# Four stacked graph-convolution layers with residual and layer normalisation

A Trainium2 kernel in raw Bass, and a series of changes to it. Each change is traced through the code, then its result is given.

Each of four passes multiplies the node features by the adjacency matrix, as 16 chunks of 512 columns with 16 groups of four tiles per chunk. The sync engine streams the groups through four slots of `a_raw`. Pass 0 multiplies `xa` by `a_raw` directly while the vector and scalar engines gather row and column sums; passes 1 to 3 split both operands into high and low float32r parts and add three products per tile in PSUM. While one chunk accumulates, the epilogue of the chunk before it (scale, weight, bias, residual, layer normalisation) runs between its groups. Counting semaphores order all of this, including the reuse of the bytes of `xa` and `rowacc` by `x_hi` and `a_lo` once pass 0 has finished with them.

## The inputs

The reference program's inputs, by name, type and shape:

~~~text
x: float32 [8192, 128]
adj: float32 [8192, 8192]
L0_gnn_t: float32 [1]
L0_gnn_alpha: float32 [1]
L0_gnn_W: float32 [128, 128]
L0_gnn_b: float32 [128]
L2_gnn_W: float32 [128, 128]
L2_gnn_b: float32 [128]
L3_gnn_kernel: float32 [128, 128]
L3_gnn_bias: float32 [128]
L3_gnn_beta: float32 [8192]
~~~

## The kernel

This version passes the check below.

~~~python
import concourse.bass as bass
from concourse import mybir
from contextlib import ExitStack
P = 128
N = 8192
D = 128
TILES = N // P
CHUNK = 512
CHUNKS = N // CHUNK
SUB = CHUNK // P
GT = 4
GROUPS = TILES // GT
GW = GT * CHUNK
PASSES = 4
PG = CHUNKS * GROUPS
RAW = 4
HI = 4
LO = 2
EPS_LN = 1e-5
EPS_DEG = 1e-8
FMAX = 3.4028234663852886e38
def build(nc, x_in, at_in, an_in, alpha_in, w0t_in, b0_in, w2t_in, b2_in, k3_in, b3_in, beta_in, ident_in, out):
    f32, f32r = mybir.dt.float32, mybir.dt.float32r
    ALU, ACT, AX = mybir.AluOpType, mybir.ActivationFunctionType, mybir.AxisListType
    ctx = ExitStack()
    with ctx:
        def sb(name, shape, dt=f32, stack=ctx):
            return stack.enter_context(nc.sbuf_tensor(name, shape, dt))
        def pb(name, shape):
            return ctx.enter_context(nc.psum_tensor(name, shape, f32))
        def sem(name):
            return ctx.enter_context(nc.semaphore(name))
        only_pass0 = ExitStack()
        xa = sb("xa", [P, TILES, D], stack=only_pass0)
        rowacc = sb("rowacc", [P, GW], stack=only_pass0)
        only_pass0.close()
        x_hi = sb("x_hi", [P, TILES, D], f32r)
        a_lo = sb("a_lo", [P, LO, GW], f32r)
        x_lo = sb("x_lo", [P, TILES, D], f32r)
        x = sb("x", [P, TILES, D])
        a_raw = sb("a_raw", [P, RAW, GW])
        a_hi = sb("a_hi", [P, HI, GW], f32r)
        rowfold = sb("rowfold", [P, CHUNK])
        agg = sb("agg", [P, CHUNK])
        t = sb("t", [P, SUB, D])
        own = sb("own", [P, SUB, D])
        w = {0: sb("w0", [P, D]), 2: sb("w2", [P, D]), 3: sb("w3", [P, D])}
        ident = sb("ident", [P, P])
        bias = {0: sb("b0", [P, SUB, D]), 2: sb("b2", [P, SUB, D]), 3: sb("b3", [P, SUB, D])}
        colpart = sb("colpart", [P, TILES, CHUNKS])
        rowsum = sb("rowsum", [P, TILES])
        beta = sb("beta", [P, TILES])
        inv = {p: sb(f"inv{p}", [P, TILES]) for p in range(PASSES)}
        tab = sb("tab", [P, TILES])
        tab2 = sb("tab2", [P, TILES])
        alpha = sb("alpha", [P, 1])
        rest = sb("rest", [P, 1])
        ones = sb("ones", [P, 1])
        deg = sb("deg", [P, SUB])
        degsafe = sb("degsafe", [P, SUB])
        degrec = sb("degrec", [P, SUB])
        total = sb("total", [P, SUB])
        negmean = sb("negmean", [P, SUB])
        sumsq = sb("sumsq", [P, SUB])
        var = sb("var", [P, SUB])
        rstd = sb("rstd", [P, SUB])
        minus_half = sb("minus_half", [P, TILES])
        squared = sb("squared", [P, SUB, D])
        acc = [pb("acc0", [P, CHUNK]), pb("acc1", [P, CHUNK])]
        z = pb("z", [P, SUB, D])
        rs = pb("rs", [P, CHUNK])
        junk = pb("junk", [P, GT, CHUNK])
        consts_in = sem("consts_in")
        x_in_q = [sem(f"x_in{q}") for q in range(4)]
        const_set = sem("const_set")
        xa_ready = sem("xa_ready")
        half_set = sem("half_set")
        raw_full = [sem(f"raw_full{s}") for s in range(RAW)]
        hi_ready = sem("hi_ready")
        lo_ready = sem("lo_ready")
        pe_done = sem("pe_done")
        row_added = sem("row_added")
        col_added = sem("col_added")
        halved = sem("halved")
        fold_ready = sem("fold_ready")
        rs_ready = sem("rs_ready")
        rs_copied = sem("rs_copied")
        deg_step = sem("deg_step")
        inv0_ready = sem("inv0_ready")
        tab_step = sem("tab_step")
        tabs_ready = sem("tabs_ready")
        dis_ready = sem("dis_ready")
        own_ready = sem("own_ready")
        own_used = sem("own_used")
        acc_copied = sem("acc_copied")
        z_ready = sem("z_ready")
        z_scaled = sem("z_scaled")
        biased = sem("biased")
        t_ready = sem("t_ready")
        total_ready = sem("total_ready")
        mean_ready = sem("mean_ready")
        sq_ready = sem("sq_ready")
        var_ready = sem("var_ready")
        rstd_ready = sem("rstd_ready")
        x_ready = sem("x_ready")
        xhi_ready = sem("xhi_ready")
        xlo_ready = sem("xlo_ready")
        out_done = sem("out_done")
        block = ctx.enter_context(nc.Block())
        def chunk_loop(eng, p, body):
            body(p, 0, 0, 0, True, False)
            body(p, 1, SUB, 1, False, False)
            with eng.Fori(1, CHUNKS // 2 - 1) as i:
                body(p, i * 2, i * (2 * SUB), 0, False, False)
                body(p, i * 2 + 1, i * (2 * SUB) + SUB, 1, False, False)
            body(p, CHUNKS - 2, TILES - 2 * SUB, 0, False, False)
            body(p, CHUNKS - 1, TILES - SUB, 1, False, True)
        def n_biased(p, c):
            return c + 1 + CHUNKS * {0: 0, 2: 1, 3: 2}[p]
        def n_own(p, c):
            return c + 1 + CHUNKS * {0: 0, 3: 1}[p]
        def raw_wait(p, c, g):
            return c * (16 * GROUPS // RAW) + 16 * (p * PG // RAW + g // RAW + 1)
        @block.sync
        def _(sp):
            for dst, src in ((alpha, alpha_in.partition_broadcast(P)), (ident, ident_in), (w[0], w0t_in), (w[2], w2t_in),
                             (w[3], k3_in), (beta, beta_in)):
                sp.dma_start(dst[:, :], src).then_inc(consts_in, 16)
            for p, src in ((0, b0_in), (2, b2_in), (3, b3_in)):
                for s in range(SUB):
                    sp.dma_start(bias[p][:, s, :], src.partition_broadcast(P)).then_inc(consts_in, 16)
            q = TILES // 4
            for k in range(4):
                sp.dma_start(x[:, k * q:(k + 1) * q, :], x_in[:, k * q:(k + 1) * q, :]).then_inc(x_in_q[k], 16)
            def load(src, g, s):
                sp.dma_start(a_raw[:, s, :], src[bass.ds(g, 1), :, :].rearrange("a p n -> (a p) n")).then_inc(raw_full[s], 16)
            def registers_first(g, *counts):
                sp.lower_val(g * (P * GW) * 4)
                for count in counts:
                    sp.lower_val(count)
            for s in range(RAW):
                load(at_in, s, s)
            with sp.Fori(1, PG // RAW) as i:
                for s in range(RAW):
                    used = i * RAW + (s - RAW + 1)
                    tiles_used = i * (RAW * GT) + (s - RAW + 1) * GT
                    registers_first(i * RAW + s, used, tiles_used)
                    sp.wait_ge(pe_done, used)
                    sp.wait_ge(row_added, used)
                    sp.wait_ge(col_added, tiles_used)
                    load(at_in, i * RAW + s, s)
            for s in range(RAW):
                sp.wait_ge(pe_done, PG + s - RAW + 1)
                sp.wait_ge(row_added, PG + s - RAW + 1)
                sp.wait_ge(col_added, (PG + s - RAW + 1) * GT)
                load(an_in, s, s)
            for p, src in ((1, an_in), (2, at_in), (3, at_in)):
                with sp.Fori(1 if p == 1 else 0, PG // RAW) as i:
                    for s in range(RAW):
                        used = i * RAW + ((p - 1) * PG + s - RAW + 1)
                        registers_first(i * RAW + s, used)
                        sp.wait_ge(lo_ready, used)
                        load(src, i * RAW + s, s)
        @block.tensor
        def _(pe):
            pe.wait_ge(consts_in, 16 * 18)
            pe.wait_ge(const_set, 2)
            def messages(p, n, par):
                pe.wait_ge(acc_copied, n)
                if not isinstance(n, int) or n > 1:
                    pe.wait_ge(z_scaled, n - 1)
                for s in range(SUB):
                    part = agg[:, s * P:(s + 1) * P]
                    if p == 1:
                        last = nc.tensor.transpose(z[:, s, :], part, ident[:, :])
                    else:
                        last = nc.tensor.matmul(z[:, s, :], part, w[p][:, :], start=True, stop=True)
                last.then_inc(z_ready, 1)
            def row_sums(n):
                pe.wait_ge(fold_ready, n)
                if not isinstance(n, int) or n > 1:
                    pe.wait_ge(rs_copied, n - 1)
                for s in range(SUB):
                    last = nc.tensor.matmul(rs[:, s:s + 1], rowfold[:, s * P:(s + 1) * P], ones[:, :], start=True, stop=True)
                last.then_inc(rs_ready, 1)
            def body(p, c, tile0, par, first, last_chunk):
                n = c + p * CHUNKS
                if not (p == 0 and first) and not (p == 0 and par == 1 and isinstance(c, int) and c == 1):
                    pe.wait_ge(acc_copied, n - 1)
                for g in range(GROUPS):
                    if g == 2 and not (p == 0 and first):
                        before = p - 1 if first else p
                        if before == 0:
                            row_sums(n)
                        messages(before, n, 1 - par)
                    if g == 12 and p in (0, 3):
                        pe.wait_ge(own_ready, n_own(p, c))
                        for s in range(SUB):
                            last = nc.tensor.matmul(acc[par][:, s * P:(s + 1) * P], own[:, s, :], ident[:, :], start=False, stop=False)
                        last.then_inc(own_used, 1)
                    G = (p * PG + g) if p else g
                    if p == 0:
                        if first and g % (GROUPS // 4) == 0:
                            pe.wait_ge(xa_ready, g // (GROUPS // 4) + 1)
                        pe.wait_ge(raw_full[g % RAW], raw_wait(p, c, g))
                        for k in range(GT):
                            last = nc.tensor.matmul(acc[par][:, :], xa[:, g * GT + k, :], a_raw[:, g % RAW, k * CHUNK:(k + 1) * CHUNK],
                                                    start=(g == 0 and k == 0), stop=(g == GROUPS - 1 and k == GT - 1))
                    else:
                        if first:
                            pe.wait_ge(xhi_ready, (p - 1) * GROUPS + g + 1)
                            pe.wait_ge(xlo_ready, (p - 1) * GROUPS + g + 1)
                        pe.wait_ge(hi_ready, c * GROUPS + ((p - 1) * PG + g + 1))
                        for k in range(GT):
                            mov = a_hi[:, g % HI, k * CHUNK:(k + 1) * CHUNK]
                            nc.tensor.matmul(acc[par][:, :], x_hi[:, g * GT + k, :], mov, start=(g == 0 and k == 0), stop=False)
                            nc.tensor.matmul(acc[par][:, :], x_lo[:, g * GT + k, :], mov, start=False, stop=False)
                        pe.wait_ge(lo_ready, c * GROUPS + ((p - 1) * PG + g + 1))
                        for k in range(GT):
                            last = nc.tensor.matmul(acc[par][:, :], x_hi[:, g * GT + k, :], a_lo[:, g % LO, k * CHUNK:(k + 1) * CHUNK],
                                                    start=False, stop=(g == GROUPS - 1 and k == GT - 1))
                    last.then_inc(pe_done, 1)
            for p in range(PASSES):
                chunk_loop(pe, p, body)
            messages(PASSES - 1, PASSES * CHUNKS, 1)
        @block.scalar
        def _(act):
            def copy_acc(n, par):
                act.wait_ge(pe_done, n * GROUPS)
                if not isinstance(n, int) or n > 1:
                    act.wait_ge(z_ready, n - 1)
                nc.scalar.activation(agg[:, :], acc[par][:, :], ACT.Copy).then_inc(acc_copied, 1)
            def scale_z(p, n, tile0):
                act.wait_ge(z_ready, n)
                if p == 0:
                    act.wait_ge(inv0_ready, n)
                if not isinstance(n, int) or n > 1:
                    act.wait_ge(x_ready, n - 1)
                for s in range(SUB):
                    last = nc.scalar.activation(t[:, s, :], z[:, s, :], ACT.Copy, scale=inv[p][:, bass.ds(tile0 + s, 1)])
                last.then_inc(z_scaled, 1)
            def squares(n):
                act.wait_ge(mean_ready, n)
                if not isinstance(n, int) or n > 1:
                    act.wait_ge(var_ready, n - 1)
                    act.wait_ge(sq_ready, n - 1)
                for s in range(SUB):
                    last = nc.scalar.activation(squared[:, s, :], t[:, s, :], ACT.Square, bias=negmean[:, s:s + 1],
                                                accum_out=sumsq[:, s:s + 1])
                last.then_inc(sq_ready, 1)
            def x_high(p, q):
                act.wait_ge(pe_done, p * PG + (CHUNKS - 1) * GROUPS + q + 1)
                act.wait_ge(x_ready, p * CHUNKS + q + 1)
                if p == 1:
                    for s in range(SUB):
                        k = q * SUB + s
                        last = nc.scalar.activation(x_hi[:, k, :], x[:, k, :], ACT.Copy, scale=inv[2][:, k:k + 1])
                else:
                    last = nc.scalar.activation(x_hi[:, q * SUB:(q + 1) * SUB, :], x[:, q * SUB:(q + 1) * SUB, :], ACT.Copy)
                last.then_inc(xhi_ready, 1)
            def store(n, tile0):
                act.wait_ge(x_ready, n)
                act.dma_start(out[:, bass.ds(tile0, SUB), :], x[:, bass.ds(tile0, SUB), :]).then_inc(out_done, 16)
            def epilogue(p, n, tile0, par, g):
                if g == 3:
                    copy_acc(n, par)
                if g == 6:
                    scale_z(p, n, tile0)
                if g == 8:
                    squares(n)
                if g == 13 and p == PASSES - 1:
                    store(n, tile0)
            def body(p, c, tile0, par, first, last_chunk):
                n = c + p * CHUNKS
                for g in range(GROUPS):
                    if not (p == 0 and first):
                        before = p - 1 if first else p
                        epilogue(before, n, TILES - SUB if first else tile0 - SUB, 1 - par, g)
                    if last_chunk and p < PASSES - 1 and g >= 4:
                        x_high(p, g - 4)
                    if first and p > 0 and g < 3:
                        x_high(p - 1, GROUPS - 4 + g)
                    if first and p > 0 and g == 13:
                        x_high(p - 1, GROUPS - 1)
                    act.wait_ge(raw_full[g % RAW], raw_wait(p, c, g))
                    if p == 0:
                        for k in range(GT):
                            tile = g * GT + k
                            if not (first and g == 0):
                                act.wait_ge(col_added, c * TILES + (tile - GT + 1))
                            nc.scalar.activation(junk[:, k, :], a_raw[:, g % RAW, k * CHUNK:(k + 1) * CHUNK], ACT.Copy,
                                                 accum_out=colpart[:, tile, bass.ds(c, 1)]).then_inc(col_added, 1)
                    else:
                        if not (p == 1 and first and g < HI):
                            act.wait_ge(pe_done, c * GROUPS + (p * PG + g - HI + 1))
                        nc.scalar.activation(a_hi[:, g % HI, :], a_raw[:, g % RAW, :], ACT.Copy).then_inc(hi_ready, 1)
            act.wait_ge(consts_in, 16 * 18)
            for p in range(PASSES):
                chunk_loop(act, p, body)
            for g in range(GROUPS):
                epilogue(PASSES - 1, PASSES * CHUNKS, TILES - SUB, 1, g)
            act.wait_ge(out_done, 16 * CHUNKS)
        @block.gpsimd
        def _(pool):
            nc.gpsimd.memset(minus_half[:, :], -0.5).then_inc(half_set, 1)
            pool.wait_ge(half_set, 1)
            def inv_std(n):
                pool.wait_ge(var_ready, n)
                nc.gpsimd.tensor_tensor(rstd[:, :], var[:, :], minus_half[:, 0:SUB], ALU.pow).then_inc(rstd_ready, 1)
            with pool.Fori(1, CHUNKS + 1) as n:
                inv_std(n)
            pool.wait_ge(tabs_ready, 1)
            nc.gpsimd.tensor_tensor(inv[2][:, :], tab2[:, :], minus_half[:, :], ALU.pow).then_inc(dis_ready, 1)
            with pool.Fori(CHUNKS + 1, PASSES * CHUNKS + 1) as n:
                inv_std(n)
        @block.vector
        def _(dve):
            nc.vector.memset(ones[:, :], 1.0).then_inc(const_set, 1)
            dve.wait_ge(consts_in, 16 * 18)
            nc.vector.tensor_scalar(rest[:, :], alpha[:, :], -1.0, 1.0, ALU.mult, ALU.add).then_inc(const_set, 1)
            q = TILES // 4
            for k in range(4):
                dve.wait_ge(x_in_q[k], 16)
                nc.vector.tensor_scalar(xa[:, k * q:(k + 1) * q, :], x[:, k * q:(k + 1) * q, :], alpha[:, :], None, ALU.mult).then_inc(xa_ready, 1)
            dve.wait_ge(const_set, 2)
            def degrees(n, tile0):
                dve.wait_ge(rs_ready, n)
                nc.vector.tensor_copy(rowsum[:, bass.ds(tile0, SUB)], rs[:, 0:SUB])
                nc.vector.tensor_scalar(deg[:, :], rs[:, 0:SUB], alpha[:, :], rest[:, :], ALU.mult, ALU.add).then_inc(rs_copied, 1)
                dve.wait_ge(rs_copied, n)
                nc.vector.scalar_tensor_tensor(degsafe[:, :], deg[:, :], 0.0, deg[:, :], ALU.is_equal, ALU.add).then_inc(deg_step, 1)
                dve.wait_ge(deg_step, n * 2 - 1)
                nc.vector.reciprocal(degrec[:, :], degsafe[:, :]).then_inc(deg_step, 1)
                dve.wait_ge(deg_step, n * 2)
                nc.vector.scalar_tensor_tensor(inv[0][:, bass.ds(tile0, SUB)], deg[:, :], 0.0, degrec[:, :], ALU.not_equal, ALU.mult).then_inc(inv0_ready, 1)
            def tables():
                dve.wait_ge(col_added, PG * GT)
                dve.wait_ge(rs_copied, CHUNKS)
                nc.vector.tensor_reduce(tab[:, :], colpart[:, :, :], AX.X, ALU.add).then_inc(tab_step, 1)
                dve.wait_ge(tab_step, 1)
                nc.vector.reciprocal(inv[1][:, :], tab[:, :]).then_inc(tab_step, 1)
                dve.wait_ge(tab_step, 2)
                nc.vector.tensor_scalar(tab[:, :], inv[1][:, :], FMAX, -FMAX, ALU.min, ALU.max).then_inc(tab_step, 1)
                dve.wait_ge(tab_step, 3)
                nc.vector.scalar_tensor_tensor(tab2[:, :], tab[:, :], FMAX, tab[:, :], ALU.is_lt, ALU.mult).then_inc(tab_step, 1)
                dve.wait_ge(tab_step, 4)
                nc.vector.scalar_tensor_tensor(inv[1][:, :], tab2[:, :], -FMAX, tab2[:, :], ALU.is_gt, ALU.mult).then_inc(tab_step, 1)
                nc.vector.tensor_tensor(tab[:, :], rowsum[:, :], beta[:, :], ALU.add).then_inc(tab_step, 1)
                dve.wait_ge(tab_step, 6)
                nc.vector.reciprocal(inv[3][:, :], tab[:, :]).then_inc(tab_step, 1)
                nc.vector.tensor_scalar(tab2[:, :], rowsum[:, :], EPS_DEG, None, ALU.add).then_inc(tab_step, 1)
                dve.wait_ge(tab_step, 8)
                nc.vector.tensor_copy(tab[:, 0:1], tab[:, 0:1]).then_inc(tabs_ready, 1)
            def add_message(p, n, c, tile0):
                xt = x[:, bass.ds(tile0, SUB), :]
                dve.wait_ge(z_scaled, n)
                if p == 1:
                    nc.vector.tensor_tensor(t[:, :, :], t[:, :, :], xt, ALU.add).then_inc(t_ready, 1)
                else:
                    nc.vector.tensor_tensor(t[:, :, :], t[:, :, :], bias[p][:, :, :], ALU.add).then_inc(biased, 1)
                    dve.wait_ge(biased, n_biased(p, c))
                    if p == 0:
                        nc.vector.scalar_tensor_tensor(t[:, :, :], t[:, :, :], 0.0, xt, ALU.max, ALU.add).then_inc(t_ready, 1)
                    else:
                        nc.vector.tensor_tensor(t[:, :, :], t[:, :, :], xt, ALU.add).then_inc(t_ready, 1)
                dve.wait_ge(t_ready, n)
                nc.vector.tensor_reduce(total[:, :], t[:, :, :], AX.X, ALU.add).then_inc(total_ready, 1)
                dve.wait_ge(total_ready, n)
                nc.vector.tensor_scalar(negmean[:, :], total[:, :], -1.0 / D, None, ALU.mult).then_inc(mean_ready, 1)
            def variance(n):
                dve.wait_ge(sq_ready, n)
                nc.vector.tensor_scalar(var[:, :], sumsq[:, :], 1.0 / D, EPS_LN, ALU.mult, ALU.add).then_inc(var_ready, 1)
            def normalise(n, tile0):
                dve.wait_ge(rstd_ready, n)
                for s in range(SUB):
                    last = nc.vector.tensor_scalar(x[:, bass.ds(tile0 + s, 1), :], t[:, s, :], negmean[:, s:s + 1], rstd[:, s:s + 1],
                                                   ALU.add, ALU.mult)
                last.then_inc(x_ready, 1)
            def own_share(p, c, tile0):
                m = n_own(p, c)
                if not isinstance(m, int) or m > 1:
                    dve.wait_ge(own_used, m - 1)
                if p == 0:
                    last = nc.vector.tensor_scalar(own[:, :, :], x[:, bass.ds(tile0, SUB), :], rest[:, :], None, ALU.mult)
                else:
                    for s in range(SUB):
                        last = nc.vector.tensor_scalar(own[:, s, :], x[:, bass.ds(tile0 + s, 1), :], beta[:, bass.ds(tile0 + s, 1)], None, ALU.mult)
                last.then_inc(own_ready, 1)
            def x_low(p, k0):
                dve.wait_ge(xhi_ready, p * CHUNKS + k0 + 1)
                if p == 1:
                    for s in range(SUB):
                        k = k0 * SUB + s
                        last = nc.vector.scalar_tensor_tensor(x_lo[:, k, :], x[:, k, :], inv[2][:, k:k + 1], x_hi[:, k, :].bitcast(f32),
                                                              ALU.mult, ALU.subtract)
                else:
                    r = slice(k0 * SUB, (k0 + 1) * SUB)
                    last = nc.vector.tensor_tensor(x_lo[:, r, :], x[:, r, :], x_hi[:, r, :].bitcast(f32), ALU.subtract)
                last.then_inc(xlo_ready, 1)
            def epilogue(p, n, c, tile0, g):
                if g == 4 and p == 0:
                    degrees(n, tile0)
                if g == 7:
                    add_message(p, n, c, tile0)
                if g == 9:
                    variance(n)
                if g == 10:
                    normalise(n, tile0)
            def body(p, c, tile0, par, first, last_chunk):
                n = c + p * CHUNKS
                for g in range(GROUPS):
                    if not (p == 0 and first):
                        if first:
                            epilogue(p - 1, n, CHUNKS - 1, TILES - SUB, g)
                        else:
                            epilogue(p, n, c - 1, tile0 - SUB, g)
                    if g == 5 and p in (0, 3):
                        own_share(p, c, tile0)
                    if p == 1 and first and g == 12:
                        tables()
                    if last_chunk and p < PASSES - 1 and g >= 4:
                        x_low(p, g - 4)
                    if first and p > 0 and g < 3:
                        x_low(p - 1, GROUPS - 4 + g)
                    if first and p > 0 and g == 13:
                        x_low(p - 1, GROUPS - 1)
                    if p == 0:
                        dve.wait_ge(raw_full[g % RAW], raw_wait(p, c, g))
                        if not (first and g == 0):
                            dve.wait_ge(row_added, c * GROUPS + g)
                        if g == 0:
                            if not first:
                                dve.wait_ge(fold_ready, c)
                            nc.vector.tensor_copy(rowacc[:, :], a_raw[:, g % RAW, :]).then_inc(row_added, 1)
                        else:
                            nc.vector.tensor_tensor(rowacc[:, :], rowacc[:, :], a_raw[:, g % RAW, :], ALU.add).then_inc(row_added, 1)
                    else:
                        if p == 1 and first and g == 0:
                            dve.wait_ge(fold_ready, CHUNKS)
                        dve.wait_ge(hi_ready, c * GROUPS + ((p - 1) * PG + g + 1))
                        if not (p == 1 and first and g < LO):
                            dve.wait_ge(pe_done, c * GROUPS + (p * PG + g - LO + 1))
                        nc.vector.tensor_tensor(a_lo[:, g % LO, :], a_raw[:, g % RAW, :], a_hi[:, g % HI, :].bitcast(f32), ALU.subtract).then_inc(lo_ready, 1)
                if p == 0:
                    dve.wait_ge(row_added, (c + 1) * GROUPS)
                    nc.vector.tensor_tensor(rowacc[:, 0:GW // 2], rowacc[:, 0:GW // 2], rowacc[:, GW // 2:GW], ALU.add).then_inc(halved, 1)
                    dve.wait_ge(halved, c + 1)
                    if not first:
                        dve.wait_ge(rs_ready, c)
                    nc.vector.tensor_tensor(rowfold[:, :], rowacc[:, 0:CHUNK], rowacc[:, CHUNK:2 * CHUNK], ALU.add).then_inc(fold_ready, 1)
            for p in range(PASSES):
                chunk_loop(dve, p, body)
            for g in range(GROUPS):
                epilogue(PASSES - 1, PASSES * CHUNKS, CHUNKS - 1, TILES - SUB, g)
def kernel(x, adj, L0_gnn_t, L0_gnn_alpha, L0_gnn_W, L0_gnn_b, L2_gnn_W, L2_gnn_b, L3_gnn_kernel, L3_gnn_bias, L3_gnn_beta):
    import numpy as np
    import concourse.bacc as bacc
    from concourse.bass_utils import run_bass_kernel_spmd
    def stream(m):
        m = m.reshape(GROUPS, GT, P, CHUNKS, CHUNK).transpose(3, 0, 2, 1, 4)
        return np.ascontiguousarray(m).reshape(PG, P, GW)
    def rows_on_partitions(v):
        return np.ascontiguousarray(v.reshape(TILES, P, -1).transpose(1, 0, 2))
    adj = np.asarray(adj)
    arrays = {
        "x_in": rows_on_partitions(np.asarray(x)),
        "at_in": stream(adj.T),
        "an_in": stream(adj),
        "alpha_in": np.ascontiguousarray(L0_gnn_alpha),
        "w0t_in": np.ascontiguousarray(np.asarray(L0_gnn_W).T),
        "b0_in": np.ascontiguousarray(L0_gnn_b),
        "w2t_in": np.ascontiguousarray(np.asarray(L2_gnn_W).T),
        "b2_in": np.ascontiguousarray(L2_gnn_b),
        "k3_in": np.ascontiguousarray(L3_gnn_kernel),
        "b3_in": np.ascontiguousarray(L3_gnn_bias),
        "beta_in": rows_on_partitions(np.asarray(L3_gnn_beta)).reshape(P, TILES),
        "ident_in": np.eye(P, dtype=np.float32),
    }
    nc = bacc.Bacc("TRN2", target_bir_lowering=False, num_devices=1)
    ins = [nc.dram_tensor(k, v.shape, mybir.dt.from_np(v.dtype), kind="ExternalInput").ap() for k, v in arrays.items()]
    out = nc.dram_tensor("out", (P, TILES, D), mybir.dt.float32, kind="ExternalOutput").ap()
    build(nc, *ins, out)
    r = run_bass_kernel_spmd(nc, [arrays], core_ids=[0])
    return np.ascontiguousarray(np.asarray(r.results[0]["out"]).transpose(1, 0, 2)).reshape(N, D)
~~~

## The check

Each version is built for the chip and then run in the instruction-level simulator with its race detector on. The run must end, and the outputs must be finite and agree with the reference within bounds. A version can fail by a data race (a PSUM bank conflict among them), a semaphore race, a deadlock, NaN or inf, wrong values, a read of memory that it has not written, or a refusal by the build. The simulator fills memory that was never written with NaN and refuses most reads of bytes that still belong to an earlier tile.

## Change 1, to the kernel above

~~~diff
--- before.py
+++ after.py
@@ -134,20 +134,13 @@
                 sp.dma_start(x[:, k * q:(k + 1) * q, :], x_in[:, k * q:(k + 1) * q, :]).then_inc(x_in_q[k], 16)
             def load(src, g, s):
                 sp.dma_start(a_raw[:, s, :], src[bass.ds(g, 1), :, :].rearrange("a p n -> (a p) n")).then_inc(raw_full[s], 16)
-            def registers_first(g, *counts):
-                sp.lower_val(g * (P * GW) * 4)
-                for count in counts:
-                    sp.lower_val(count)
             for s in range(RAW):
                 load(at_in, s, s)
             with sp.Fori(1, PG // RAW) as i:
                 for s in range(RAW):
-                    used = i * RAW + (s - RAW + 1)
-                    tiles_used = i * (RAW * GT) + (s - RAW + 1) * GT
-                    registers_first(i * RAW + s, used, tiles_used)
-                    sp.wait_ge(pe_done, used)
-                    sp.wait_ge(row_added, used)
-                    sp.wait_ge(col_added, tiles_used)
+                    sp.wait_ge(pe_done, i * RAW + (s - RAW + 1))
+                    sp.wait_ge(row_added, i * RAW + (s - RAW + 1))
+                    sp.wait_ge(col_added, i * (RAW * GT) + (s - RAW + 1) * GT)
                     load(at_in, i * RAW + s, s)
             for s in range(RAW):
                 sp.wait_ge(pe_done, PG + s - RAW + 1)
@@ -157,9 +150,7 @@
             for p, src in ((1, an_in), (2, at_in), (3, at_in)):
                 with sp.Fori(1 if p == 1 else 0, PG // RAW) as i:
                     for s in range(RAW):
-                        used = i * RAW + ((p - 1) * PG + s - RAW + 1)
-                        registers_first(i * RAW + s, used)
-                        sp.wait_ge(lo_ready, used)
+                        sp.wait_ge(lo_ready, i * RAW + ((p - 1) * PG + s - RAW + 1))
                         load(src, i * RAW + s, s)
         @block.tensor
         def _(pe):
@@ -435,8 +426,6 @@
                         else:
                             nc.vector.tensor_tensor(rowacc[:, :], rowacc[:, :], a_raw[:, g % RAW, :], ALU.add).then_inc(row_added, 1)
                     else:
-                        if p == 1 and first and g == 0:
-                            dve.wait_ge(fold_ready, CHUNKS)
                         dve.wait_ge(hi_ready, c * GROUPS + ((p - 1) * PG + g + 1))
                         if not (p == 1 and first and g < LO):
                             dve.wait_ge(pe_done, c * GROUPS + (p * PG + g - LO + 1))
~~~

The change removes the helper `registers_first`, writing the sync engine's wait counts inline, and drops the vector engine's wait on `fold_ready` before the first write of `a_lo`. Two things are to be checked: whether the first `a_lo` write is ordered after the last read of `rowacc`, whose bytes it takes, and whether every inline wait count and `load` address has the right value when used.

`rowacc` is allocated right after `xa` and released with `only_pass0`; `x_hi` has `xa`'s size, so `a_lo[:, 0, :]` takes exactly `rowacc`'s bytes. The last reader of `rowacc` is the addition into `rowfold` ending chunk 15 of pass 0, which raises `fold_ready` to 16. The first writer is the subtraction into `a_lo` at pass 1, group 0. Before it the vector engine waits for `xhi_ready` 13 in `x_low` and for `hi_ready` 1. Behind those stand `pe_done` 253, `x_ready` 13 and `raw_full[0]`, none of which needs the sixteenth fold. The engine's own last covering wait is `halved` 16, passed before the fold. The write races with that read. Both stand in one in-order queue, with `x_low`'s subtraction between them, but no semaphore wait orders them, and the race detector asks for one.

`registers_first` only calls `sp.lower_val` and returns nothing. Inline, `i * RAW + (s - RAW + 1)` is still the slot's previous group plus one, and `col_added` is four times that. The `load` index `i * RAW + s` ends at 255 of 256. This place holds; the race remains.

Verdict: it fails with a data race.

Result: the version failed with a data race.

~~~text
RaceCondition: Single-core race (core 0)
WRITE(a_lo) without proper synchronization with prior op READ(rowacc) which is DVE instruction #532, but this WRITE is only synchronized with DVE instructions through #531.
Prior Instruction I-10054 : DVE TensorTensor wait:S[rs_ready]>=15 out=[dt.float32@rowfold_set:[[512, 128], [1, 512]]] in=[dt.float32@rowacc_set:[[2048, 128], [1, 512]], dt.float32@rowacc_set+512:[[2048, 128], [1, 512]]] op=AluOpType.add  update:S[fold_ready]++1
Current Instruction I-10058 : DVE TensorTensor wait:S[hi_ready]>=1 out=[dt.float32r@a_lo_set:[[4096, 128], [1, 2048]]] in=[dt.float32@a_raw_set:[[8192, 128], [1, 2048]], dt.float32@a_hi_set:[[8192, 128], [1, 2048]]] op=AluOpType.subtract  update:S[lo_ready]++1
~~~

## Change 2, to the kernel above

~~~diff
--- before.py
+++ after.py
@@ -32,6 +32,7 @@
             return ctx.enter_context(nc.semaphore(name))
         only_pass0 = ExitStack()
         xa = sb("xa", [P, TILES, D], stack=only_pass0)
+        sb("lo_of_pass0", [P, GW], stack=only_pass0)
         rowacc = sb("rowacc", [P, GW], stack=only_pass0)
         only_pass0.close()
         x_hi = sb("x_hi", [P, TILES, D], f32r)
~~~

The change allocates an unused tensor, `lo_of_pass0`, between `xa` and `rowacc` in `only_pass0`, which moves `rowacc` up by one `GW`-wide row. Two things are to be checked: whether the moved `rowacc` shares bytes only with `a_lo` and stays clear of `x_lo`, and whether the wait on `fold_ready` precedes the first write to the `a_lo` slot now lying over `rowacc`.

`xa` takes 64 * 128 * 4 bytes, 32 KiB per partition, and each `GW` row of 2048 floats takes 8 KiB. Counted from the start of `xa`, `lo_of_pass0` covers 32 to 40 KiB and `rowacc` 40 to 48 KiB. After `only_pass0.close()`, `x_hi` covers 0 to 32 KiB, `a_lo` 32 to 48 KiB and `x_lo` starts at 48 KiB. So `rowacc` is exactly `a_lo[:, 1, :]`. The `x_low` writes in pass 0's last chunk, made while `rowacc` is still in use, begin where `rowacc` ends.

The last access to `rowacc` is the addition into `rowfold` of chunk 15; it waits for `halved` 16 and raises `fold_ready` to 16. The vector engine waits for `fold_ready` at `CHUNKS`, 16, before pass 1's group 0 subtraction. Slot 1 is first written at group 1, later in the same stream, so that wait precedes it. Slot 0 now lies over `lo_of_pass0`, which nothing reads or writes. The tensor engine reads each slot only after `lo_ready` shows it fully written.

Verdict: it passes the check.

Result: the version passed the check.

## Change 3, on top of change 2

~~~diff
--- before.py
+++ after.py
@@ -16,6 +16,7 @@
 RAW = 4
 HI = 4
 LO = 2
+SPLIT0 = 4
 EPS_LN = 1e-5
 EPS_DEG = 1e-8
 FMAX = 3.4028234663852886e38
@@ -75,6 +76,7 @@
         x_in_q = [sem(f"x_in{q}") for q in range(4)]
         const_set = sem("const_set")
         xa_ready = sem("xa_ready")
+        xa_hi_ready = sem("xa_hi_ready")
         half_set = sem("half_set")
         raw_full = [sem(f"raw_full{s}") for s in range(RAW)]
         hi_ready = sem("hi_ready")
@@ -120,6 +122,14 @@
             return c + 1 + CHUNKS * {0: 0, 2: 1, 3: 2}[p]
         def n_own(p, c):
             return c + 1 + CHUNKS * {0: 0, 3: 1}[p]
+        def split(p, g):
+            return p > 0 or g % SPLIT0 == SPLIT0 - 1
+        def n_split(p, c, g):
+            if p == 0:
+                return c * (GROUPS // SPLIT0) + (g // SPLIT0 + 1)
+            return c * GROUPS + (PG // SPLIT0 + (p - 1) * PG + g + 1)
+        def lo_slot(p, g):
+            return 0 if p == 0 else g % LO
         def raw_wait(p, c, g):
             return c * (16 * GROUPS // RAW) + 16 * (p * PG // RAW + g // RAW + 1)
         @block.sync
@@ -158,7 +168,7 @@
             for p, src in ((1, an_in), (2, at_in), (3, at_in)):
                 with sp.Fori(1 if p == 1 else 0, PG // RAW) as i:
                     for s in range(RAW):
-                        used = i * RAW + ((p - 1) * PG + s - RAW + 1)
+                        used = i * RAW + (PG // SPLIT0 + (p - 1) * PG + s - RAW + 1)
                         registers_first(i * RAW + s, used)
                         sp.wait_ge(lo_ready, used)
                         load(src, i * RAW + s, s)
@@ -200,25 +210,25 @@
                             last = nc.tensor.matmul(acc[par][:, s * P:(s + 1) * P], own[:, s, :], ident[:, :], start=False, stop=False)
                         last.then_inc(own_used, 1)
                     G = (p * PG + g) if p else g
-                    if p == 0:
-                        if first and g % (GROUPS // 4) == 0:
-                            pe.wait_ge(xa_ready, g // (GROUPS // 4) + 1)
+                    if p == 0 and first and g % (GROUPS // 4) == 0:
+                        pe.wait_ge(xa_ready, g // (GROUPS // 4) + 1)
+                    if not split(p, g):
                         pe.wait_ge(raw_full[g % RAW], raw_wait(p, c, g))
                         for k in range(GT):
                             last = nc.tensor.matmul(acc[par][:, :], xa[:, g * GT + k, :], a_raw[:, g % RAW, k * CHUNK:(k + 1) * CHUNK],
                                                     start=(g == 0 and k == 0), stop=(g == GROUPS - 1 and k == GT - 1))
                     else:
-                        if first:
+                        if first and p > 0:
                             pe.wait_ge(xhi_ready, (p - 1) * GROUPS + g + 1)
                             pe.wait_ge(xlo_ready, (p - 1) * GROUPS + g + 1)
-                        pe.wait_ge(hi_ready, c * GROUPS + ((p - 1) * PG + g + 1))
+                        pe.wait_ge(hi_ready, n_split(p, c, g))
                         for k in range(GT):
                             mov = a_hi[:, g % HI, k * CHUNK:(k + 1) * CHUNK]
                             nc.tensor.matmul(acc[par][:, :], x_hi[:, g * GT + k, :], mov, start=(g == 0 and k == 0), stop=False)
                             nc.tensor.matmul(acc[par][:, :], x_lo[:, g * GT + k, :], mov, start=False, stop=False)
-                        pe.wait_ge(lo_ready, c * GROUPS + ((p - 1) * PG + g + 1))
+                        pe.wait_ge(lo_ready, n_split(p, c, g))
                         for k in range(GT):
-                            last = nc.tensor.matmul(acc[par][:, :], x_hi[:, g * GT + k, :], a_lo[:, g % LO, k * CHUNK:(k + 1) * CHUNK],
+                            last = nc.tensor.matmul(acc[par][:, :], x_hi[:, g * GT + k, :], a_lo[:, lo_slot(p, g), k * CHUNK:(k + 1) * CHUNK],
                                                     start=False, stop=(g == GROUPS - 1 and k == GT - 1))
                     last.then_inc(pe_done, 1)
             for p in range(PASSES):
@@ -284,6 +294,10 @@
                     if first and p > 0 and g == 13:
                         x_high(p - 1, GROUPS - 1)
                     act.wait_ge(raw_full[g % RAW], raw_wait(p, c, g))
+                    if split(p, g):
+                        if not (p == 0 and first and g < HI):
+                            act.wait_ge(pe_done, c * GROUPS + (p * PG + g - HI + 1))
+                        nc.scalar.activation(a_hi[:, g % HI, :], a_raw[:, g % RAW, :], ACT.Copy).then_inc(hi_ready, 1)
                     if p == 0:
                         for k in range(GT):
                             tile = g * GT + k
@@ -425,6 +439,18 @@
                         x_low(p - 1, GROUPS - 4 + g)
                     if first and p > 0 and g == 13:
                         x_low(p - 1, GROUPS - 1)
+                    if split(p, g):
+                        if p == 1 and first and g == 0:
+                            dve.wait_ge(fold_ready, CHUNKS)
+                        dve.wait_ge(hi_ready, n_split(p, c, g))
+                        if p == 0:
+                            if not (first and g < SPLIT0):
+                                dve.wait_ge(pe_done, c * GROUPS + (g - SPLIT0 + 1))
+                        else:
+                            back = 1 if p == 1 and first and g == 0 else LO
+                            dve.wait_ge(pe_done, c * GROUPS + (p * PG + g - back + 1))
+                        nc.vector.tensor_tensor(a_lo[:, lo_slot(p, g), :], a_raw[:, g % RAW, :], a_hi[:, g % HI, :].bitcast(f32),
+                                                ALU.subtract).then_inc(lo_ready, 1)
                     if p == 0:
                         dve.wait_ge(raw_full[g % RAW], raw_wait(p, c, g))
                         if not (first and g == 0):
@@ -435,13 +461,6 @@
                             nc.vector.tensor_copy(rowacc[:, :], a_raw[:, g % RAW, :]).then_inc(row_added, 1)
                         else:
                             nc.vector.tensor_tensor(rowacc[:, :], rowacc[:, :], a_raw[:, g % RAW, :], ALU.add).then_inc(row_added, 1)
-                    else:
-                        if p == 1 and first and g == 0:
-                            dve.wait_ge(fold_ready, CHUNKS)
-                        dve.wait_ge(hi_ready, c * GROUPS + ((p - 1) * PG + g + 1))
-                        if not (p == 1 and first and g < LO):
-                            dve.wait_ge(pe_done, c * GROUPS + (p * PG + g - LO + 1))
-                        nc.vector.tensor_tensor(a_lo[:, g % LO, :], a_raw[:, g % RAW, :], a_hi[:, g % HI, :].bitcast(f32), ALU.subtract).then_inc(lo_ready, 1)
                 if p == 0:
                     dve.wait_ge(row_added, (c + 1) * GROUPS)
                     nc.vector.tensor_tensor(rowacc[:, 0:GW // 2], rowacc[:, 0:GW // 2], rowacc[:, GW // 2:GW], ALU.add).then_inc(halved, 1)
~~~

The change sends every fourth group of pass 0 through the `a_hi`/`a_lo` matmuls, with `a_lo` slot 0 lying over `lo_of_pass0`, and renumbers the counts through `n_split`. Two things are to be checked: whether the `hi_ready` and `lo_ready` counts match their increments in every pass, and whether `x_hi` and `x_lo` hold the split of `xa` whenever pass 0's matmuls read them.

In pass 0 groups 3, 7, 11 and 15 of each chunk raise `lo_ready`, 64 in all, and `n_split` adds `PG // SPLIT0` = 64 afterwards, so `lo_ready` matches. `hi_ready` matches in pass 0 only. The scalar engine gains a copy under `if split(p, g):`, yet the `else:` branch of `if p == 0:` keeps its own copy and increment. Pass 1's group 0 therefore takes `hi_ready` from 64 to 66, the count group 1 waits for before its slot is filled.

That fault starts in pass 1. In pass 0, chunk 0, group 3, the tensor engine waits for `hi_ready` 1 and then reads `x_hi[:, 12, :]`. The opening vector loop still writes only `xa`; `xa_hi_ready` is declared and never raised. The first writer of `x_hi` is `x_high(0, 0)` in chunk 15, and `x_low` follows it. `x_hi` lies over `xa`, so group 3 reads bytes that still belong to `xa`. `x_lo`, read by the next matmul, has not been written by then either. The read of `x_hi` comes first and is refused.

Verdict: it reads memory that it has not written, or goes out of bounds.

Result: the version read memory that it had not written, or went out of bounds.

~~~text
RuntimeError: Attempt to read data for sbuf tensor x_hi (id: 9) accessed memory that's potentially conflicting with
  - xa (line 29, 
~~~
